# A change to a kernel

A Trainium2 kernel in Tile. Each change is traced through the code before it is run; then its result is given, and at the end why.

## The inputs

The reference program's inputs, by name, type and shape:

~~~text
L0_attn_x: float32 [8, 512, 128]
L0_attn_wavelengths: float32 [128]
L0_attn_phase_bias: float32 [128]
L0_attn_Wq: float32 [128, 128]
L0_attn_bq: float32 [128]
L0_attn_Wk: float32 [128, 128]
L0_attn_bk: float32 [128]
L0_attn_Wv: float32 [128, 128]
L0_attn_bv: float32 [128]
L0_attn_Wo: float32 [128, 128]
L0_attn_bo: float32 [128]
L0_ffn_gate_w: float32 [8, 128]
L0_ffn_expert_w: float32 [8, 128, 128]
L1_attn_W_in: float32 [128, 512]
L1_attn_K_conv: float32 [4, 1, 256]
L1_attn_b_conv: float32 [256]
L1_attn_W_x: float32 [128, 96]
L1_attn_W_dt: float32 [64, 256]
L1_attn_b_dt: float32 [256]
L1_attn_A_log: float32 [256, 16]
L1_attn_D: float32 [256]
L1_attn_W_out: float32 [256, 128]
L1_attn_b_out: float32 [128]
L1_ffn_sim_matrix: float32 [128, 16]
L1_ffn_gates: float32 [16]
L1_ffn_q_proj: float32 [16, 128, 64]
L1_ffn_k_proj: float32 [16, 128, 64]
L1_ffn_v_proj: float32 [16, 128, 64]
L1_ffn_o_proj: float32 [16, 64, 128]
~~~

## The kernel

This version passes the check below. Parts that the changes do not touch are left out, as marked.

~~~python
import math
from contextlib import ExitStack
import concourse.bass as bass
import concourse.tile as tile
from concourse import mybir
from concourse._compat import with_exitstack
from concourse.masks import make_identity
F32 = mybir.dt.float32
FR = mybir.dt.float32r
BF = mybir.dt.bfloat16
I32 = mybir.dt.int32
AF = mybir.ActivationFunctionType
ALU = mybir.AluOpType
AX = mybir.AxisListType
P = 128
EPS = 1e-5
EXP_LN = "natural_log_exp_and_others"
ROUND = 12582912.0
TWO_PI = 2.0 * math.pi
HALF_DOWN = 0.49999997
MOE_ACT = (1, 3, 5, 7)
QKV_ACT = (1, 3, 5, 7)
PART_BUFS, HS_BUFS, DA_BUFS = 3, 3, 3
LN_BUFS = dict(xn=1, xnT=1, xp=2)
GROUPS = ((0, 1, 2, 3), (4, 5, 6, 7))
WAVE, PHASE, BQ, BK, BV, BCONV, DSKIP, ALOG, NCOLS = 0, 1, 2, 3, 4, 5, 7, 9, 41
BO, BOUT, GATES, WAVER, BDT, KCONV, NROWS = 0, 128, 256, 272, 400, 656, 1680
# ... lines 28 to 45 left out
):
    nc = tc.nc
    B, S, C = x_in.shape
    J = S // P
    NE0 = gate_w.shape[1]
    NE1 = sim_w.shape[1]
    HD1 = 64
    W3 = 3 * HD1
    NH = 2
    NS = 16
    DTR = 64
    const = ctx.enter_context(tc.tile_pool(name="const", bufs=1))
    small = ctx.enter_context(tc.tile_pool(name="small", bufs=2))
    dram = ctx.enter_context(tc.tile_pool(name="dram", bufs=2, space=bass.MemoryType.DRAM))
    f32 = lambda ap: ap.bitcast(F32)
    since, fence = [], [None]
    def behind(i, name):
        tc.add_manual_dep(
            i.ins,
            name,
            mybir.DependencyInfo(mybir.DependencyClass.NoSync, mybir.DependencyReason.DATA),
            reason="table order",
        )
    def act(*args, **kwargs):
        i = nc.scalar.activation(*args, **kwargs)
        if fence[0] is not None:
            behind(i, fence[0])
        since.append(i.ins.name)
    def other_table(calls):
        for args, kwargs in calls:
            i = nc.scalar.activation(*args, **kwargs)
            for name in since:
                behind(i, name)
            since[:] = [i.ins.name]
        keep_exp_ln()
    def keep_exp_ln():
        i = nc.scalar.preload_act_table_set(EXP_LN)
        for name in since:
            behind(i, name)
        since[:] = []
        fence[0] = i.ins.name
    def weave(parts):
        steps = []
        for i, (start, end, n, gen) in enumerate(parts):
            steps += [(start + (end - start) * k / n, i, gen) for k in range(n)]
        for _, _, gen in sorted(steps, key=lambda v: v[:2]):
            next(gen)
        for _, _, _, gen in parts:
            for _ in gen:
                raise AssertionError("a step too many")
    xs = [const.tile([P, J, C], F32, tag=f"x{b}", name=f"x{b}") for b in range(B)]
    def load_x(b):
        nc.sync.dma_start(xs[b], x_in[b].rearrange("(j p) c -> p j c", p=P))
    def load(pool, name, src, tag=None):
        t = pool.tile(list(src.shape), F32, tag=tag or name, name=name)
        nc.sync.dma_start(t, src)
        return t
# ... lines 103 to 105 left out
    ident = const.tile([P, P], F32, tag="ident", name="ident")
    make_identity(nc, ident)
    ident_bf = const.tile([P, P], BF, tag="ident_bf", name="ident_bf")
    nc.vector.tensor_copy(ident_bf, ident)
    ones = const.tile([P, P], F32, tag="ones", name="ones")
    nc.gpsimd.memset(ones, 1.0)
    half_pi = const.tile([P, 1], F32, tag="half_pi", name="half_pi")
    nc.gpsimd.memset(half_pi, math.pi / 2)
    mask = const.tile([P, P], BF, tag="mask", name="mask")
# ... lines 115 to 118 left out
    rank_i = small.tile([P, NE1], I32, tag="rank_i", name="rank_i", bufs=1)
    nc.gpsimd.iota(rank_i, pattern=[[-1, NE1]], base=NE1, channel_multiplier=0)
    rank = const.tile([P, NE1], F32, tag="rank", name="rank")
    nc.vector.tensor_copy(rank, rank_i)
    def split_into(hi, lo, src):
        nc.scalar.copy(hi, src)
        nc.vector.tensor_sub(lo, src, f32(hi))
    def parts_of(pool, shape, name):
        return [pool.tile(shape, FR, tag=f"{name}_{i}", name=f"{name}_{i}") for i in ("hi", "lo")]
    def split(pool, src, name):
        both = parts_of(pool, list(src.shape), name)
        split_into(*both, src)
        return both
    def product3(out, lhs, rhs, first=True, final=True):
        for k, (a, b) in enumerate(((0, 0), (0, 1), (1, 0))):
            nc.tensor.matmul(out, lhsT=lhs[a], rhs=rhs[b], start=first and k == 0, stop=final and k == 2)
    def rsqrt(v, name, up=0):
        n = v.shape[1]
        y = small.tile([P, n], F32, tag=f"rs_y{n}", name=f"y_{name}")
        a = small.tile([P, n], F32, tag=f"rs_a{n}", name=f"a_{name}")
        act(a, v, AF.Ln, scale=float(2.0 ** (2 * up)))
        act(y, a, AF.Exp, scale=-0.5)
        if up:
            nc.vector.tensor_scalar_mul(y, y, float(2.0**up))
        nc.vector.tensor_mul(a, v, y)
        nc.vector.scalar_tensor_tensor(a, a, -0.5, y, ALU.mult, ALU.mult)
        nc.vector.scalar_tensor_tensor(y, a, 1.5, y, ALU.add, ALU.mult)
        return y
    def ln_scales(g, name):
        n = len(g) * J
        tile_of = lambda tag, *more: small.tile([P, n, *more], F32, tag=f"{tag}{n}", name=f"{tag}_{name}")
# ... lines 150 to 165 left out
    def normed(lnp, b, i, scales, name, pt):
        x, (rstd, off, _) = xs[b], scales
        xn = lnp.tile([P, J, C], F32, tag="xn", name=f"xn_{name}", bufs=LN_BUFS["xn"])
# ... lines 169 to 179 left out
    def normed_whole(lnp, psum, b, i, scales, name, kind=""):
        pt = psum("tr", [P, S], f"ptx_{name}")
        normed(lnp, b, i, scales, name, pt)
        xnT = lnp.tile([P, S], F32, tag=f"xnT{kind}", name=f"xnT_{name}", bufs=LN_BUFS[f"xnT{kind}"])
        nc.scalar.copy(xnT, pt)
        return xnT
    def halves_of(lnp, xnT, name, kind=""):
        xp = [lnp.tile([P, S], FR, tag=f"x{i}{kind}", name=f"x{i}_{name}", bufs=LN_BUFS[f"xp{kind}"]) for i in "hl"]
        nc.scalar.copy(xp[0], xnT)
        nc.gpsimd.tensor_sub(xp[1], xnT, f32(xp[0]))
        return xp
    def tok(parts, j):
        return [t[:, j * P : (j + 1) * P] for t in parts]
    def bc(v, n):
        return v.unsqueeze(2).to_broadcast([P, v.shape[1], n])
    def gate_tile(tag, r, n, name):
        return small.tile([P, r, NE1], F32, tag=f"{tag}_{r}", name=f"{tag}_{name}", bufs=1)[:, :, :n]
    def first_max(lg, name):
        _, r, n = lg.shape
        m = small.tile([P, r], F32, tag=f"{name[:2]}m{r}", name=f"m_{name}", bufs=2)
        nc.vector.tensor_reduce(m, lg, AX.X, ALU.max)
        oh = gate_tile(f"{name[:2]}oh", r, n, name)
        nc.vector.tensor_tensor(oh, lg, bc(m, n), ALU.is_equal)
        rk = rank[:, NE1 - n :].unsqueeze(1).to_broadcast([P, r, n])
        nc.vector.tensor_mul(oh, oh, rk)
        top = small.tile([P, r], F32, tag=f"top_r{r}", name=f"r_{name}", bufs=2)
        nc.vector.tensor_reduce(top, oh, AX.X, ALU.max)
        nc.vector.tensor_tensor(oh, rk, bc(top, n), ALU.is_equal)
        return m, oh
    def top2(lg, name):
        m1, oh1 = first_max(lg, f"t1{name}")
        rest = gate_tile("rest", lg.shape[1], lg.shape[2], name)
        nc.vector.scalar_tensor_tensor(rest, oh1, -1e30, lg, ALU.mult, ALU.add)
        m2, oh2 = first_max(rest, f"t2{name}")
        return m1, oh1, m2, oh2
    MOE_STEPS = 1 + 2 * J + 1
    def moe_gates(pool, psum, g, name, held):
        scales = ln_scales(g, name)
        yield
        r = len(g) * J
        lg = gate_tile("lg", r, NE0, name)
        xnTs = []
        for i, b in enumerate(g):
            xnT = normed_whole(pool, psum, b, i, scales, f"{name}{b}")
            pl = psum("tr", [P, J, NE0], f"pl_{name}{b}")
            for j in range(J):
                nc.tensor.matmul(pl[:, j, :], lhsT=xnT[:, j * P : (j + 1) * P], rhs=gw, start=True, stop=True)
            nc.scalar.copy(lg[:, i * J : (i + 1) * J, :], pl)
            xnTs.append(xnT)
            yield
        m1, oh1, m2, oh2 = top2(lg, name)
        e = small.tile([P, r], F32, tag=f"moe_e{r}", name=f"e_{name}")
        nc.vector.tensor_sub(e, m2, m1)
        act(e, e, AF.Exp)
        s = small.tile([P, r], F32, tag=f"moe_r{r}", name=f"s_{name}")
        nc.vector.tensor_scalar(s, e, 1.0, 2.0, ALU.add, ALU.mult)
        nc.vector.reciprocal(s, s)
        nc.vector.tensor_mul(e, e, s)
        nc.vector.tensor_mul(oh1, oh1, bc(s, NE0))
        nc.vector.tensor_mul(oh2, oh2, bc(e, NE0))
        w = small.tile([P, r, NE0], F32, tag=f"moe_w{r}", name=f"w_{name}", bufs=2)
        nc.vector.tensor_add(w, oh1, oh2)
        for i, b in enumerate(g):
            held[name[:2], b] = xnTs[i], w[:, i * J : (i + 1) * J, :]
        yield
    def moe(pool, psum, b, name, held):
        x = xs[b]
        xnT, w = held.pop((name[:2], b))
        xp = halves_of(pool, xnT, name)
        yield
        sums = {}
        half = NE0 // 2
        for h in range(2):
            for j in range(J):
# ... lines 254 to 257 left out
                for i in range(half):
                    k = h * half + i
                    if k in MOE_ACT:
                        if k not in sums:
                            sums[k] = pool.tile(
# ... lines 263 to 275 left out
    PHASE_STEPS = 5 + 2 * J
    def scales_of(g, name, held):
        scales = ln_scales(g, name)
        for i, b in enumerate(g):
            held[name[:2], b] = i, scales
        yield
    def phase_attention(pool, psum, b, held):
        xnT = normed_whole(pool, psum, b, *held.pop(("pa", b)), f"pa{b}", "a")
        xp = halves_of(pool, xnT, f"pa{b}", "a")
        yield
        angles = []
        for i in range(2):
            pq = psum("mm", [P, S], f"pq_{b}_{i}")
            product3(pq, [t[:, i, :] for t in wqk], xp)
            turn = pool.tile([P, S], F32, tag="turn", name=f"turn_{b}_{i}")
            nc.scalar.activation(turn, pq, AF.Identity, bias=shift[:, i : i + 1])
            n = pool.tile([P, S], F32, tag="whole", name=f"n_{b}_{i}", bufs=1)
            nc.vector.tensor_scalar(n, turn, ROUND, ROUND, ALU.add, ALU.subtract)
            f = pool.tile([P, S], F32, tag="frac", name=f"f_{b}_{i}", bufs=2)
            nc.vector.tensor_sub(f, turn, n)
            nc.vector.tensor_scalar(f, f, HALF_DOWN, -HALF_DOWN, ALU.min, ALU.max)
            a = pool.tile([P, S], F32, tag="absf", name=f"a_{b}_{i}", bufs=2)
# ... lines 298 to 303 left out
        vo = pool.tile([P, J, C + 1], F32, tag="vo", name=f"vo_{b}")
# ... lines 305 to 307 left out
        hi = pool.tile([P, 4, S], FR, tag="trig_hi", name=f"trig_hi_{b}")
        lo = pool.tile([P, 4, S], FR, tag="trig_lo", name=f"trig_lo_{b}")
# ... lines 310 to 321 left out
        eT = pool.tile([P, J, S], F32, tag="eT", name=f"eT_{b}")
        for j in range(J):
            pc = psum("mm", [P, S], f"pc_{b}_{j}")
            for i in range(2):
                product3(
# ... lines 327 to 331 left out
                )
            act(eT[:, j, :], pc, AF.Exp, scale=1.0 / math.sqrt(P))
            yield
        for q in range(J):
            pz = psum("acc", [P, C + 1], f"pz_{b}_{q}")
            for j in range(J):
                nc.tensor.matmul(
                    pz, lhsT=eT[:, j, q * P : (q + 1) * P], rhs=vo[:, j, :], start=j == 0, stop=j == J - 1
                )
            r = small.tile([P, 1], F32, tag="pa_r", name=f"par_{b}_{q}")
            nc.vector.reciprocal(r, pz[:, C : C + 1])
            nc.vector.scalar_tensor_tensor(xs[b][:, q, :], pz[:, :C], r, xs[b][:, q, :], ALU.mult, ALU.add)
            yield
    QKV_STEPS = 1 + NE1 // 2 * 2 + 1
    ATT_STEPS = 1 + 2 * J + NE1 // 2 + 1
    def expert_gates(pool, psum, g, name, held):
        scales = ln_scales(g, name)
        rstd, _, cv = scales
        r = len(g) * J
        ss = small.tile([P, r], F32, tag=f"ea_ss{r}", name=f"ss_{name}")
        nc.vector.tensor_mul(ss, rstd, rstd)
        nc.vector.tensor_mul(ss, ss, cv)
        nc.vector.tensor_scalar_max(ss, ss, 1e-24)
        rn = rsqrt(ss, f"ea_{name}", up=20)
        yield
        lg = gate_tile("lg", r, NE1, name)
        xnTs = []
        for i, b in enumerate(g):
            rows = slice(i * J, (i + 1) * J)
            xnT = normed_whole(pool, psum, b, i, scales, f"{name}{b}")
            pl = psum("tr", [P, J, NE1], f"pl_{name}{b}")
            for j in range(J):
                nc.tensor.matmul(pl[:, j, :], lhsT=xnT[:, j * P : (j + 1) * P], rhs=simn, start=True, stop=True)
            nc.vector.tensor_mul(lg[:, rows, :], pl, bc(rn[:, rows], NE1))
            xnTs.append(xnT)
            yield
        nc.vector.tensor_sub(lg, lg, sg.unsqueeze(1).to_broadcast([P, r, NE1]))
        m1, oh1, _, oh2 = top2(lg, name)
        gm = small.tile([P, r], F32, tag=f"gm{r}", name=f"gm_{name}")
        nc.vector.tensor_scalar_max(gm, m1, 0.0)
        off = small.tile([P, r], F32, tag=f"off{r}", name=f"off_{name}")
        nc.vector.tensor_scalar(off, m1, 0.0, None, ALU.is_le)
        nc.vector.tensor_add(oh1, oh1, oh2)
        nc.vector.tensor_mul(oh1, oh1, bc(off, NE1))
        nc.vector.scalar_tensor_tensor(oh1, lg, 0.0, oh1, ALU.is_gt, ALU.add)
        rw = small.tile([P, r, NE1], F32, tag=f"rw{r}", name=f"rw_{name}", bufs=2)
        nc.vector.scalar_tensor_tensor(rw, lg, 0.0, bc(gm, NE1), ALU.max, ALU.subtract)
        act(rw, rw, AF.Exp)
        nc.vector.tensor_mul(rw, rw, oh1)
        rs = small.tile([P, r], F32, tag=f"rs{r}", name=f"rs_{name}")
        nc.vector.tensor_reduce(rs, rw, AX.X, ALU.add)
        nc.vector.reciprocal(rs, rs)
        nc.vector.tensor_mul(rw, rw, bc(rs, NE1))
        yield
        n = len(g)
        rw2 = pool.tile([P, J, n, 2, NE1], F32, tag="xn", name=f"rw2_{name}", bufs=LN_BUFS["xn"])
        of_batch = lambda k: rw2[:, :, :, k, :].rearrange("p j i e -> p i j e")
        rw4 = rw.rearrange("p (i j) e -> p i j e", j=J)
        nc.vector.tensor_copy(of_batch(0).bitcast(FR), rw4)
        nc.vector.tensor_sub(of_batch(1), rw4, of_batch(0))
        prw = psum("tr", [n * 2 * NE1, S], f"prw_{name}")
        for j in range(J):
            nc.tensor.transpose(
                prw[:, j * P : (j + 1) * P], rw2[:, j].rearrange("p i k e -> p (i k e)"), ident
            )
        rwT = pool.tile([n * 2 * NE1, S], FR, tag="rwT", name=f"rwT_{name}")
        nc.scalar.copy(rwT, prw)
        for i, b in enumerate(g):
            held[name[:2], b] = xnTs[i], rw[:, i * J : (i + 1) * J, :], (rwT, i * 2 * NE1)
        yield
    def expert_qkv(pool, psum, b, name, held):
        xnT, rw, rwT = held[name[:2], b]
        xp = halves_of(pool, xnT, name)
        yield
        qkv = pool.tile([P, J, W3], F32, tag="qkv", name=f"qkv_{name}")
        sums = None
        for h in range(NE1 // 2):
            parts = None
            for j in range(J):
                pp = psum("mm", [P, 2, W3], f"pp_{name}_{j}_{h}")
                product3(
                    pp.rearrange("p e w -> p (e w)"),
                    tok(xp, j),
                    [t[:, h * 2 * W3 : (h + 1) * 2 * W3] for t in pw],
                )
                if h in QKV_ACT:
                    if parts is None:
                        parts = [
                            pool.tile([P, J, W3], F32, tag="part", name=f"part_{name}_{h}_{i}", bufs=PART_BUFS)
                            for i in range(2)
                        ]
                    for i in range(2):
                        k = 2 * h + i
                        nc.scalar.activation(parts[i][:, j, :], pp[:, i, :], AF.Copy, scale=rw[:, j, k : k + 1])
                else:
                    for i in range(2):
                        k = 2 * h + i
                        if k == 0:
                            nc.vector.tensor_scalar_mul(qkv[:, j, :], pp[:, i, :], rw[:, j, k : k + 1])
                        else:
                            nc.vector.scalar_tensor_tensor(
                                qkv[:, j, :], pp[:, i, :], rw[:, j, k : k + 1], qkv[:, j, :], ALU.mult, ALU.add
                            )
                if j == 1:
                    yield
            if parts is not None:
                if sums is None:
                    sums = pool.tile([P, J, W3], F32, tag="sums", name=f"sums_{name}", bufs=1)
                    nc.gpsimd.tensor_add(sums, parts[0], parts[1])
                else:
                    nc.gpsimd.tensor_add(sums, sums, parts[0])
                    nc.gpsimd.tensor_add(sums, sums, parts[1])
            yield
        vv = pool.tile([P, J, 2, HD1], F32, tag="vv", name=f"vv_{name}", bufs=1)
        nc.gpsimd.tensor_add(
            vv,
            qkv[:, :, 2 * HD1 :].unsqueeze(2).to_broadcast([P, J, 2, HD1]),
            sums[:, :, 2 * HD1 :].unsqueeze(2).to_broadcast([P, J, 2, HD1]),
        )
        nc.gpsimd.tensor_add(qkv[:, :, : 2 * HD1], qkv[:, :, : 2 * HD1], sums[:, :, : 2 * HD1])
        held[name[:2], b] = qkv, vv, rwT
        yield
    def expert_attend(pool, psum, b, name, held, store):
        x = xs[b]
        qkv, vv, (rwT, r0) = held.pop((name[:2], b))
        own = slice(r0, r0 + 2 * NE1)
        qkT = pool.tile([HD1, 2, S], F32, tag="qkT", name=f"qkT_{name}", bufs=1)
        for i in range(2):
            pt = psum("tr", [HD1, S], f"pqk_{name}_{i}")
            for j in range(J):
                nc.tensor.transpose(pt[:, j * P : (j + 1) * P], qkv[:, j, i * HD1 : (i + 1) * HD1], ident)
            nc.scalar.activation(qkT[:, i, :], pt, AF.Copy, scale=1.0 if i else 1.0 / math.sqrt(HD1))
        yield
        den = small.tile([P, J], F32, tag="den", name=f"den_{name}")
        pat = psum("acc", [P, S], f"pat_{name}")
        for q in range(J):
            n = (q + 1) * P
            psc = psum("mm", [P, S], f"psc_{name}_{q}")
            nc.tensor.matmul(psc[:, :n], lhsT=qkT[:, 0, q * P : n], rhs=qkT[:, 1, :n], start=True, stop=False)
            nc.tensor.matmul(psc[:, q * P : n], lhsT=ident_bf, rhs=mask, start=False, stop=True)
            nm = small.tile([P, 1], F32, tag="nm", name=f"nm_{name}_{q}")
            nc.vector.tensor_reduce(nm, psc[:, :n], AX.X, ALU.max, negate=True)
            s = pool.tile([P, S], F32, tag="s", name=f"s_{name}_{q}")
# ... lines 475 to 479 left out
            sT = pool.tile([P, S], F32, tag="sT", name=f"sT_{name}_{q}")
# ... lines 481 to 490 left out
        atT = pool.tile([P, S], F32, tag="atT", name=f"atT_{name}", bufs=1)
        nc.scalar.copy(atT, pat)
        nc.vector.tensor_scalar_mul(den, den, 2.0)
        nc.vector.reciprocal(den, den)
        po = psum("acc", [P, J, C], f"po_{name}")
        for m in range(NE1 // 2):
            pm = psum("mm", [P, S], f"pm_{name}_{m}")
            nc.tensor.matmul(pm, lhsT=sel[own, m, :], rhs=rwT[own], start=True, stop=True)
            mixed = pool.tile([P, S], F32, tag="mixed", name=f"mixed_{name}_{m}", bufs=3)
            nc.vector.tensor_mul(mixed, pm, atT)
            for j in range(J):
                nc.tensor.matmul(
                    po[:, j, :],
                    lhsT=mixed[:, j * P : (j + 1) * P],
                    rhs=ow[:, m, :],
                    start=(m, j) == (0, 0),
                    stop=(m, j) == (NE1 // 2 - 1, J - 1),
                    skip_group_check=True,
                )
            yield
        for j in range(J):
            nc.vector.scalar_tensor_tensor(
                x[:, j, :], po[:, j, :], den[:, j : j + 1], x[:, j, :], ALU.mult, ALU.add
            )
        if store:
            nc.sync.dma_start(out[b].rearrange("(j p) c -> p j c", p=P), x)
        yield
    PRE_STEPS = 1 + 8 + 4 + 2 + 1 + 2
    SCAN_STEPS = NS * NH
    POST_STEPS = 1 + NH + J + 1
    def scan_prepare(pool, psum, b, held):
        xpad = [pool.tile([P, S + 4], FR, tag=f"xpad{i}", name=f"xpad{i}_{b}", bufs=1) for i in range(2)]
        for t in xpad:
            nc.gpsimd.memset(f32(t)[:, 0:1], 0.0)
            nc.gpsimd.memset(f32(t)[:, S + 1 :], 0.0)
        pt = psum("tr", [P, S], f"ptx_ss{b}")
        normed(pool, b, *held.pop(("ss", b)), f"ss{b}", pt)
        xp = [t[:, 1 : S + 1] for t in xpad]
        nc.scalar.copy(xp[0], pt)
        nc.vector.tensor_sub(xp[1], pt, f32(xp[0]))
        yield
        u = pool.tile([P, NH, S], F32, tag="u", name=f"u_{b}", bufs=1)
        for h in range(NH):
            px = psum("mm", [P, S], f"px_{b}_{h}")
            for k in range(4):
                product3(
# ... lines 537 to 544 left out
        z = pool.tile([P, J, NH * P], F32, tag="z", name=f"z_{b}")
# ... lines 546 to 553 left out
        br = pool.tile([P, S], FR, tag="br", name=f"br_{b}")
        nc.scalar.copy(br, pbc)
        nc.vector.tensor_sub(br[32 : 32 + NS], pbc[32 : 32 + NS], f32(br[32 : 32 + NS]))
        cr = pool.tile([P, S], F32, tag="cr", name=f"cr_{b}", bufs=1)
        nc.scalar.copy(cr[64 : 64 + NS], pbc[64 : 64 + NS])
        cd = dram.tile([NS, S], F32, tag="cd", name=f"cd_{b}")
# ... lines 560 to 563 left out
        dr = pool.tile([P, S], FR, tag="cr", name=f"dr_{b}", bufs=1)
# ... lines 565 to 569 left out
        dl = pool.tile([P, NH, S], F32, tag="dl", name=f"dl_{b}")
        du = pool.tile([P, NH, S], F32, tag="du", name=f"du_{b}")
        held[b] = u, z, dl, du, br, cd
        for h in range(NH):
# ... lines 574 to 578 left out
            e = pool.tile([P, S], F32, tag="sp_e", name=f"spe_{b}_{h}", bufs=1)
            w = pool.tile([P, S], F32, tag="sp_w", name=f"spw_{b}_{h}", bufs=1)
            nc.scalar.activation(e, pz, AF.Abs)
            act(e, e, AF.Exp, scale=-1.0)
            nc.scalar.activation(w, e, AF.Identity, bias=ones[:, 0:1])
            nc.vector.scalar_tensor_tensor(e, w, -1.0, e, ALU.add, ALU.subtract)
            l = w
            act(l, w, AF.Ln)
            nc.vector.scalar_tensor_tensor(l, pz, 0.0, l, ALU.max, ALU.add)
            nc.gpsimd.tensor_sub(dl[:, h, :], l, e)
            nc.gpsimd.tensor_mul(du[:, h, :], dl[:, h, :], u[:, h, :])
            yield
    def scan_states(pool, psum, b, held):
        u, z, dl, du, br, cd = held[b]
        ys = [psum("acc", [P, 2, NH * P], f"ys_{b}_{i}") for i in range(2)]
        held[b] = z, ys
        for j in range(J):
            for h in range(NH):
                nc.tensor.matmul(
                    ys[j // 2][:, j % 2, h * P : (h + 1) * P],
                    lhsT=u[:, h, j * P : (j + 1) * P],
                    rhs=dskip[:, h, :],
                    start=(j % 2, h) == (0, 0),
                    stop=False,
                    skip_group_check=True,
                )
        for n in range(NS):
            cn = pool.tile([P, S], F32, tag="cn", name=f"cn_{b}_{n}", bufs=3)
            nc.sync.dma_start(cn, cd[n : n + 1, :].to_broadcast([P, S]))
            hs = pool.tile([P, NH, S], F32, tag="hs", name=f"hs_{b}_{n}", bufs=HS_BUFS)
            for h in range(NH):
                db = psum("mm", [P, S], f"db_{b}_{n}_{h}")
                nc.tensor.matmul(
                    db, lhsT=eyeb[:, n : n + 1].to_broadcast([P, P]), rhs=br, start=True, stop=True
                )
                da = pool.tile([P, S], F32, tag="da", name=f"da_{b}_{n}_{h}", bufs=DA_BUFS)
                act(da, dl[:, h, :], AF.Exp, scale=a_neg[:, h * NS + n : h * NS + n + 1])
                nc.vector.tensor_mul(db, db, du[:, h, :])
                nc.vector.tensor_tensor_scan(hs[:, h, :], da, db, 0.0, ALU.mult, ALU.add)
                if h == 0:
                    yield
            nc.gpsimd.tensor_mul(hs, hs, cn.unsqueeze(1).to_broadcast([P, NH, S]))
            for j in range(J):
                for h in range(NH):
                    nc.tensor.matmul(
                        ys[j // 2][:, j % 2, h * P : (h + 1) * P],
                        lhsT=hs[:, h, j * P : (j + 1) * P],
                        rhs=ident,
                        is_transpose=True,
                        start=False,
                        stop=(n, j % 2, h) == (NS - 1, 1, 1),
                        skip_group_check=True,
                    )
            yield
    def scan_finish(pool, psum, b, held):
        z, ys = held.pop(b)
        for i in range(2):
            nc.vector.tensor_mul(z[:, 2 * i : 2 * i + 2, :], ys[i], z[:, 2 * i : 2 * i + 2, :])
        yield
        yzT = []
        for h in range(NH):
            pt = psum("tr", [P, S], f"pyz_{b}_{h}")
            for j in range(J):
                nc.tensor.transpose(pt[:, j * P : (j + 1) * P], z[:, j, h * P : (h + 1) * P], ident)
            yzT.append(pool.tile([P, S], F32, tag=("sp_e", "sp_w")[h], name=f"yzT_{b}_{h}", bufs=1))
            nc.scalar.copy(yzT[h], pt)
            yield
        po = psum("tr", [P, J, C], f"pso_{b}")
        nc.tensor.matmul(
            po, lhsT=ones2, rhs=bout.unsqueeze(1).to_broadcast([2, J, C]), start=True, stop=False, skip_group_check=True
        )
        for j in range(J):
            for h in range(NH):
                nc.tensor.matmul(
                    po[:, j, :],
                    lhsT=yzT[h][:, j * P : (j + 1) * P],
                    rhs=wout[:, h, :],
                    start=False,
                    stop=(j, h) == (J - 1, NH - 1),
                    skip_group_check=True,
                )
            yield
        nc.vector.tensor_add(xs[b], po, xs[b])
        yield
    MOE_T, PHASE_T, EXPERT_T, SCAN_T = 8.0, 12.0, 32.0, 44.0
    def moe_parts(pool, psum, t, g, name, held):
        parts = [(t - 2.5 * MOE_T, t - 0.2 * MOE_T, len(g) + 2, moe_gates(pool, psum, g, name, held))]
        for i, b in enumerate(g):
            parts.append((t + (i - 0.5) * MOE_T, t + (i + 1) * MOE_T, MOE_STEPS, moe(pool, psum, b, f"{name}{b}", held)))
        return parts
    def phase_parts(pool, psum, t, b, held):
        gen = phase_attention(pool, psum, b, held)
        return [(t - 1.7 * PHASE_T, t - 0.4 * PHASE_T, 5, gen), (t, t + PHASE_T, PHASE_STEPS - 5, gen)]
    def expert_parts(pool, psum, t, g, name, held, store):
        parts = [(t - 1.5 * EXPERT_T, t - 0.2 * EXPERT_T, len(g) + 3, expert_gates(pool, psum, g, name, held))]
        for i, b in enumerate(g):
            tb, nb = t + i * EXPERT_T, f"{name}{b}"
            parts.append((tb - 0.1 * EXPERT_T, tb + EXPERT_T, QKV_STEPS, expert_qkv(pool, psum, b, nb, held)))
            parts.append(
                (tb + 1.2 * EXPERT_T, tb + 2.2 * EXPERT_T, ATT_STEPS, expert_attend(pool, psum, b, nb, held, store))
            )
        return parts
    def scan_parts(pool, psum, t, b, held):
        return [
            (t - 0.98 * SCAN_T, t - 0.2 * SCAN_T, PRE_STEPS, scan_prepare(pool, psum, b, held)),
            (t, t + SCAN_T, SCAN_STEPS, scan_states(pool, psum, b, held)),
            (t + SCAN_T, t + 1.4 * SCAN_T, POST_STEPS, scan_finish(pool, psum, b, held)),
        ]
    cols = load(const, "cols", cols_in)
    const2 = ctx.enter_context(tc.tile_pool(name="const2", bufs=1))
    first = ExitStack()
    const1 = first.enter_context(tc.tile_pool(name="const1", bufs=1))
    ROWS1 = WAVER + P
    ps0 = tc.tile_pool(name="ps0", bufs=1, space=bass.MemoryType.PSUM)
    with tc.tile_pool(name="stage1", bufs=1) as stage, ps0 as pool0:
        ew = split(const1, load(stage, "ew", expert_w), "ew")
        for b in range(1, B):
            load_x(b)
        rows = stage.tile([P, ROWS1], F32, tag="rows", name="rows")
# ... lines 698 to 700 left out
        inv_row = stage.tile([P, P], F32, tag="inv_row", name="inv_row")
# ... lines 702 to 704 left out
        wqk_raw = stage.tile([P, 2, P], F32, tag="wqk_raw", name="wqk_raw")
        nc.vector.tensor_mul(wqk_raw, wa[:, 0:2, :], inv_row.unsqueeze(1).to_broadcast([P, 2, P]))
        wqk = split(const1, wqk_raw, "wqk")
        inv_w = const.tile([P, 1], F32, tag="inv_w", name="inv_w")
        nc.vector.tensor_scalar_add(inv_w, cols[:, WAVE : WAVE + 1], 1e-8)
        nc.vector.reciprocal(inv_w, inv_w)
        shift = const.tile([P, 2], F32, tag="shift", name="shift")
# ... lines 712 to 716 left out
        pvo = pool0.tile([P, 2, P], F32, tag="pvo", name="pvo")
# ... lines 718 to 721 left out
        wvo = const1.tile([P, P], F32, tag="wvo", name="wvo")
        nc.vector.tensor_copy(wvo, pvo[:, 0, :])
        bvo = const1.tile([P, P], F32, tag="bvo", name="bvo")
        nc.vector.tensor_add(bvo, pvo[:, 1, :], rows[:, BO : BO + P])
        simn = const.tile([P, NE1], F32, tag="simn", name="simn")
        sq = small.tile([P, NE1], F32, tag="sq", name="sq")
        nc.vector.tensor_mul(sq, simw, simw)
        pn = pool0.tile([P, NE1], F32, tag="pn", name="pn")
        nc.tensor.matmul(pn, lhsT=ones, rhs=sq, start=True, stop=True)
        nrm = small.tile([P, NE1], F32, tag="nrm", name="nrm")
# ... lines 732 to 735 left out
        sg = const.tile([P, NE1], F32, tag="sg", name="sg")
        act(sg, rows[:, GATES : GATES + NE1], AF.Exp, scale=-1.0)
        nc.vector.tensor_scalar_add(sg, sg, 1.0)
        nc.vector.reciprocal(sg, sg)
        a_neg = const.tile([P, NH * NS], F32, tag="a_neg", name="a_neg")
        act(a_neg, cols[:, ALOG : ALOG + NH * NS], AF.Exp)
        nc.vector.tensor_scalar_mul(a_neg, a_neg, -1.0)
        sel = const.tile([P, NE1 // 2, P], FR, tag="sel", name="sel")
        eye2 = stage.tile([P, NE1], F32, tag="eye2", name="eye2")
        nc.vector.tensor_reduce(eye2, ident.rearrange("r (a e) -> r e a", e=NE1), AX.X, ALU.add)
        nc.vector.tensor_copy(
            sel.rearrange("e m (i d) -> e (m i) d", i=2), eye2.unsqueeze(2).to_broadcast([P, NE1, HD1])
        )
        eyeb = const.tile([P, NS], FR, tag="eyeb", name="eyeb")
        nc.vector.tensor_add(eyeb, ident[:, :NS], ident[:, 32 : 32 + NS])
        dskip = const.tile([P, NH, P], F32, tag="dskip", name="dskip")
        for h in range(NH):
            nc.vector.tensor_scalar_mul(dskip[:, h, :], ident, cols[:, DSKIP + h : DSKIP + h + 1])
        ones2 = const.tile([2, P], FR, tag="ones2", name="ones2")
        nc.vector.tensor_copy(ones2, ones[:2])
# ... lines 756 to 760 left out
    bdt = const2.tile([2, NH * P], FR, tag="bdt", name="bdt")
    bout = const2.tile([2, C], FR, tag="bout", name="bout")
    ow = const2.tile([P, NE1 // 2, C], F32, tag="ow", name="ow")
    wout = const2.tile([P, NH, C], F32, tag="wout", name="wout")
    WEIGHT_STEPS = 6 + 1 + 4 + 1
    def weights(stage):
# ... lines 767 to 776 left out
        for k in range(4):
            tap = stage.tile([P, NH * P], F32, tag="tap", name=f"tap{k}")
# ... lines 779 to 784 left out
        wx2 = stage.tile([P, 2 * P], F32, tag="wx2", name="wx2")
# ... lines 786 to 789 left out
        wdt_raw = stage.tile([P, NH * P], F32, tag="wdt", name="wdt")
# ... lines 791 to 793 left out
        row = stage.tile([1, NH * P + C], F32, tag="row", name="row")
        nc.sync.dma_start(row[:, : NH * P], rows_in[:, BDT : BDT + NH * P])
        nc.sync.dma_start(row[:, NH * P :], rows_in[:, BOUT : BOUT + C])
        hi = stage.tile([1, NH * P + C], F32, tag="row_hi", name="row_hi")
        nc.scalar.copy(hi.bitcast(FR), row)
        nc.vector.tensor_sub(row.bitcast(FR), row, hi)
        for dst, cs in ((bdt, slice(0, NH * P)), (bout, slice(NH * P, NH * P + C))):
            nc.sync.dma_start(f32(dst[0:1, :]), hi[:, cs])
            nc.sync.dma_start(f32(dst[1:2, :]), row[:, cs])
        yield
    psp = ctx.enter_context(tc.tile_pool(name="ps", bufs=1, space=bass.MemoryType.PSUM))
    PSUM_BUFS = dict(mm=4, tr=2, acc=2)
    def psum(tag, shape, name):
        return psp.tile(shape, F32, tag=tag, name=name, bufs=PSUM_BUFS[tag])
    with tc.tile_pool(name="one", bufs=2) as pool, tc.tile_pool(name="stage2", bufs=1) as stage:
        LN_BUFS.update(xn=2, xnT=4, xp=2, xnTa=2, xpa=1)
        parts, held, t = [], {}, 0.0
        for g in GROUPS:
            parts += moe_parts(pool, psum, t + g[0] * MOE_T, g, "ma", held)
        t += B * MOE_T
        parts.append((t, t + 4 * PHASE_T, WEIGHT_STEPS, weights(stage)))
        for g in GROUPS:
            tg = t + g[0] * PHASE_T
            parts.append((tg - 1.8 * PHASE_T, tg, 1, scales_of(g, "pa", held)))
            for b in g:
                parts += phase_parts(pool, psum, t + b * PHASE_T, b, held)
        t += B * PHASE_T
        for g in GROUPS:
            parts += moe_parts(pool, psum, t + g[0] * MOE_T, g, "mb", held)
        weave(parts)
    first.close()
    with tc.tile_pool(name="two", bufs=2) as pool:
        LN_BUFS.update(xn=1, xnT=4, xp=2)
        parts, held, t = [], {}, 0.0
        for g in GROUPS:
            parts += expert_parts(pool, psum, t + g[0] * EXPERT_T, g, "ea", held, False)
        t += (B + 1.2) * EXPERT_T
        for g in GROUPS:
            tg = t + g[0] * SCAN_T
            parts.append((tg - 1.1 * SCAN_T, tg, 1, scales_of(g, "ss", held)))
            for b in g:
                parts += scan_parts(pool, psum, t + b * SCAN_T, b, held)
        t += (B + 0.5) * SCAN_T
        for g in GROUPS:
            parts += expert_parts(pool, psum, t + g[0] * EXPERT_T, g, "eb", held, True)
        weave(parts)
def _layouts(i):
    import numpy as np
    a = {k: np.asarray(v) for k, v in i.items()}
    halves = lambda v: v.reshape(2, 128, -1).transpose(1, 0, 2).reshape(128, -1)
    p = "L1_attn_"
    w = {c: a[f"L0_attn_W{c}"] for c in "qkvo"}
    return {
        "x_in": a["L0_attn_x"],
        "gate_w": a["L0_ffn_gate_w"].T,
        "expert_w": a["L0_ffn_expert_w"].transpose(2, 0, 1).reshape(128, -1),
        "wqkvo": np.stack([w["q"].T, w["k"].T, w["v"], w["o"].T], axis=1),
        "proj_w": np.concatenate([a[f"L1_ffn_{c}_proj"] for c in "qkv"], axis=2).transpose(1, 0, 2).reshape(128, -1),
        "o_w": a["L1_ffn_o_proj"].reshape(8, 128, 128).transpose(1, 0, 2),
        "sim_w": a["L1_ffn_sim_matrix"],
        "in_w": a[p + "W_in"],
        "x_w": a[p + "W_x"],
        "dt_w": a[p + "W_dt"],
        "out_w": a[p + "W_out"].reshape(2, 128, 128).transpose(1, 0, 2),
        "cols_in": np.concatenate(
            [a[f"L0_attn_{c}"].reshape(128, 1) for c in ("wavelengths", "phase_bias", "bq", "bk", "bv")]
            + [halves(a[p + c]) for c in ("b_conv", "D", "A_log")],
            axis=1,
        ),
        "rows_in": np.concatenate(
            [a["L0_attn_bo"], a[p + "b_out"], a["L1_ffn_gates"], a["L0_attn_wavelengths"], a[p + "b_dt"]]
            + [a[p + "K_conv"].reshape(-1)]
        ).reshape(1, -1),
    }
def kernel(**inputs):
# ... lines 869 to 873 left out
    for name, v in _layouts(inputs).items():
        v = np.ascontiguousarray(v)
        arrays[f"{name}_dram"] = v
        args.append(
            nc.dram_tensor(f"{name}_dram", v.shape, mybir.dt.from_np(v.dtype), kind="ExternalInput").ap()
        )
    shape = inputs["L0_attn_x"].shape
    args.append(nc.dram_tensor("out_dram", shape, F32, kind="ExternalOutput").ap())
# ... lines 882 to 885 left out
~~~

## The check

Each version is built for the chip and then run in the instruction-level simulator with its race detector on. The run must end, and the outputs must be finite and agree with the reference within bounds. A version can fail by a data race, a semaphore race, a deadlock, NaN or inf, wrong values, a read of memory that it has not written, or a refusal by the build. The simulator fills memory that was never written with NaN and refuses most reads of bytes that still belong to an earlier tile. Tile gives a tile its slot at its first write; tiles of one tag take their slots in the order in which the code first writes them, while other ready work may be reordered; a deadlock over slots is found when the kernel is built.

## Change 1, to the kernel above

~~~diff
--- before.py
+++ after.py
@@ -23,6 +23,8 @@
 PART_BUFS, HS_BUFS, DA_BUFS = 3, 3, 3
 LN_BUFS = dict(xn=1, xnT=1, xp=2)
 GROUPS = ((0, 1, 2, 3), (4, 5, 6, 7))
+BEFORE = (((0, 1), (-1.5, -0.98)), ((2, 3), (0.02, 1.02)), ((4, 5), (2.02, 3.02)), ((6, 7), (4.02, 5.02)))
+BEHIND = (((0, 1), (2.4, 3.2)), ((2, 3), (4.4, 5.2)), ((4, 5), (6.4, 6.95)), ((6,), (7.5,)), ((7,), (8.34,)))
 WAVE, PHASE, BQ, BK, BV, BCONV, DSKIP, ALOG, NCOLS = 0, 1, 2, 3, 4, 5, 7, 9, 41
 BO, BOUT, GATES, WAVER, BDT, KCONV, NROWS = 0, 128, 256, 272, 400, 656, 1680
 @with_exitstack
@@ -193,7 +195,7 @@
     def bc(v, n):
         return v.unsqueeze(2).to_broadcast([P, v.shape[1], n])
     def gate_tile(tag, r, n, name):
-        return small.tile([P, r, NE1], F32, tag=f"{tag}_{r}", name=f"{tag}_{name}", bufs=1)[:, :, :n]
+        return small.tile([P, r, n], F32, tag=tag, name=f"{tag}_{name}", bufs=1)
     def first_max(lg, name):
         _, r, n = lg.shape
         m = small.tile([P, r], F32, tag=f"{name[:2]}m{r}", name=f"m_{name}", bufs=2)
@@ -333,7 +335,7 @@
             act(eT[:, j, :], pc, AF.Exp, scale=1.0 / math.sqrt(P))
             yield
         for q in range(J):
-            pz = psum("acc", [P, C + 1], f"pz_{b}_{q}")
+            pz = psum(("acc", "ys")[q % 2], [P, C + 1], f"pz_{b}_{q}")
             for j in range(J):
                 nc.tensor.matmul(
                     pz, lhsT=eT[:, j, q * P : (q + 1) * P], rhs=vo[:, j, :], start=j == 0, stop=j == J - 1
@@ -358,7 +360,7 @@
         xnTs = []
         for i, b in enumerate(g):
             rows = slice(i * J, (i + 1) * J)
-            xnT = normed_whole(pool, psum, b, i, scales, f"{name}{b}")
+            xnT = normed_whole(pool, psum, b, i, scales, f"{name}{b}", name[1])
             pl = psum("tr", [P, J, NE1], f"pl_{name}{b}")
             for j in range(J):
                 nc.tensor.matmul(pl[:, j, :], lhsT=xnT[:, j * P : (j + 1) * P], rhs=simn, start=True, stop=True)
@@ -374,33 +376,33 @@
         nc.vector.tensor_add(oh1, oh1, oh2)
         nc.vector.tensor_mul(oh1, oh1, bc(off, NE1))
         nc.vector.scalar_tensor_tensor(oh1, lg, 0.0, oh1, ALU.is_gt, ALU.add)
-        rw = small.tile([P, r, NE1], F32, tag=f"rw{r}", name=f"rw_{name}", bufs=2)
+        rw = gate_tile("rest", r, NE1, f"e{name}")
         nc.vector.scalar_tensor_tensor(rw, lg, 0.0, bc(gm, NE1), ALU.max, ALU.subtract)
         act(rw, rw, AF.Exp)
         nc.vector.tensor_mul(rw, rw, oh1)
         rs = small.tile([P, r], F32, tag=f"rs{r}", name=f"rs_{name}")
         nc.vector.tensor_reduce(rs, rw, AX.X, ALU.add)
         nc.vector.reciprocal(rs, rs)
-        nc.vector.tensor_mul(rw, rw, bc(rs, NE1))
-        yield
         n = len(g)
-        rw2 = pool.tile([P, J, n, 2, NE1], F32, tag="xn", name=f"rw2_{name}", bufs=LN_BUFS["xn"])
-        of_batch = lambda k: rw2[:, :, :, k, :].rearrange("p j i e -> p i j e")
-        rw4 = rw.rearrange("p (i j) e -> p i j e", j=J)
-        nc.vector.tensor_copy(of_batch(0).bitcast(FR), rw4)
-        nc.vector.tensor_sub(of_batch(1), rw4, of_batch(0))
-        prw = psum("tr", [n * 2 * NE1, S], f"prw_{name}")
+        rwj = small.tile([P, J, n, NE1], F32, tag=f"rw{r}", name=f"rw_{name}", bufs=2)
+        nc.vector.tensor_mul(
+            rwj.rearrange("p j i e -> p i j e"),
+            rw.rearrange("p (i j) e -> p i j e", j=J),
+            rs.rearrange("p (i j) -> p i j", j=J).unsqueeze(3).to_broadcast([P, n, J, NE1]),
+        )
+        yield
+        prw = psum("tr", [n * NE1, S], f"prw_{name}")
         for j in range(J):
-            nc.tensor.transpose(
-                prw[:, j * P : (j + 1) * P], rw2[:, j].rearrange("p i k e -> p (i k e)"), ident
-            )
-        rwT = pool.tile([n * 2 * NE1, S], FR, tag="rwT", name=f"rwT_{name}")
+            nc.tensor.transpose(prw[:, j * P : (j + 1) * P], rwj[:, j].rearrange("p i e -> p (i e)"), ident)
+        rwT = pool.tile([n * NE1, S], F32, tag="xn", name=f"rwT_{name}", bufs=LN_BUFS["xn"])
         nc.scalar.copy(rwT, prw)
+        rwd = dram.tile([n * NE1, S], F32, tag=f"rwd{name[1]}", name=f"rwd_{name}")
+        nc.sync.dma_start(rwd, rwT)
         for i, b in enumerate(g):
-            held[name[:2], b] = xnTs[i], rw[:, i * J : (i + 1) * J, :], (rwT, i * 2 * NE1)
+            held[name[:2], b] = xnTs[i], rwj[:, :, i, :], rwd[i * NE1 : (i + 1) * NE1]
         yield
     def expert_qkv(pool, psum, b, name, held):
-        xnT, rw, rwT = held[name[:2], b]
+        xnT, rw, rwd = held[name[:2], b]
         xp = halves_of(pool, xnT, name)
         yield
         qkv = pool.tile([P, J, W3], F32, tag="qkv", name=f"qkv_{name}")
@@ -449,12 +451,11 @@
             sums[:, :, 2 * HD1 :].unsqueeze(2).to_broadcast([P, J, 2, HD1]),
         )
         nc.gpsimd.tensor_add(qkv[:, :, : 2 * HD1], qkv[:, :, : 2 * HD1], sums[:, :, : 2 * HD1])
-        held[name[:2], b] = qkv, vv, rwT
+        held[name[:2], b] = qkv, vv, rwd
         yield
     def expert_attend(pool, psum, b, name, held, store):
         x = xs[b]
-        qkv, vv, (rwT, r0) = held.pop((name[:2], b))
-        own = slice(r0, r0 + 2 * NE1)
+        qkv, vv, rwd = held.pop((name[:2], b))
         qkT = pool.tile([HD1, 2, S], F32, tag="qkT", name=f"qkT_{name}", bufs=1)
         for i in range(2):
             pt = psum("tr", [HD1, S], f"pqk_{name}_{i}")
@@ -494,9 +495,12 @@
         nc.vector.reciprocal(den, den)
         po = psum("acc", [P, J, C], f"po_{name}")
         for m in range(NE1 // 2):
-            pm = psum("mm", [P, S], f"pm_{name}_{m}")
-            nc.tensor.matmul(pm, lhsT=sel[own, m, :], rhs=rwT[own], start=True, stop=True)
-            mixed = pool.tile([P, S], F32, tag="mixed", name=f"mixed_{name}_{m}", bufs=3)
+            pm = pool.tile([P, S], F32, tag="pm", name=f"pm_{name}_{m}", bufs=3)
+            for i in range(2):
+                nc.sync.dma_start(
+                    pm[i * HD1 : (i + 1) * HD1], rwd[2 * m + i : 2 * m + i + 1].to_broadcast([HD1, S])
+                )
+            mixed = pool.tile([P, S], F32, tag="mixed", name=f"mixed_{name}_{m}", bufs=2)
             nc.vector.tensor_mul(mixed, pm, atT)
             for j in range(J):
                 nc.tensor.matmul(
@@ -517,7 +521,7 @@
         yield
     PRE_STEPS = 1 + 8 + 4 + 2 + 1 + 2
     SCAN_STEPS = NS * NH
-    POST_STEPS = 1 + NH + J + 1
+    POST_STEPS = NH + J + 1
     def scan_prepare(pool, psum, b, held):
         xpad = [pool.tile([P, S + 4], FR, tag=f"xpad{i}", name=f"xpad{i}_{b}", bufs=1) for i in range(2)]
         for t in xpad:
@@ -529,7 +533,7 @@
         nc.scalar.copy(xp[0], pt)
         nc.vector.tensor_sub(xp[1], pt, f32(xp[0]))
         yield
-        u = pool.tile([P, NH, S], F32, tag="u", name=f"u_{b}", bufs=1)
+        u = pool.tile([P, NH, S], F32, tag="u", name=f"u_{b}")
         for h in range(NH):
             px = psum("mm", [P, S], f"px_{b}_{h}")
             for k in range(4):
@@ -590,51 +594,54 @@
             yield
     def scan_states(pool, psum, b, held):
         u, z, dl, du, br, cd = held[b]
-        ys = [psum("acc", [P, 2, NH * P], f"ys_{b}_{i}") for i in range(2)]
-        held[b] = z, ys
-        for j in range(J):
-            for h in range(NH):
+        held[b] = z
+        for h in range(NH):
+            ys = psum("ys", [P, J, P], f"ys_{b}_{h}")
+            for j in range(J):
                 nc.tensor.matmul(
-                    ys[j // 2][:, j % 2, h * P : (h + 1) * P],
+                    ys[:, j, :],
                     lhsT=u[:, h, j * P : (j + 1) * P],
                     rhs=dskip[:, h, :],
-                    start=(j % 2, h) == (0, 0),
+                    start=j == 0,
                     stop=False,
                     skip_group_check=True,
                 )
-        for n in range(NS):
-            cn = pool.tile([P, S], F32, tag="cn", name=f"cn_{b}_{n}", bufs=3)
-            nc.sync.dma_start(cn, cd[n : n + 1, :].to_broadcast([P, S]))
-            hs = pool.tile([P, NH, S], F32, tag="hs", name=f"hs_{b}_{n}", bufs=HS_BUFS)
-            for h in range(NH):
-                db = psum("mm", [P, S], f"db_{b}_{n}_{h}")
-                nc.tensor.matmul(
-                    db, lhsT=eyeb[:, n : n + 1].to_broadcast([P, P]), rhs=br, start=True, stop=True
-                )
-                da = pool.tile([P, S], F32, tag="da", name=f"da_{b}_{n}_{h}", bufs=DA_BUFS)
-                act(da, dl[:, h, :], AF.Exp, scale=a_neg[:, h * NS + n : h * NS + n + 1])
-                nc.vector.tensor_mul(db, db, du[:, h, :])
-                nc.vector.tensor_tensor_scan(hs[:, h, :], da, db, 0.0, ALU.mult, ALU.add)
-                if h == 0:
-                    yield
-            nc.gpsimd.tensor_mul(hs, hs, cn.unsqueeze(1).to_broadcast([P, NH, S]))
-            for j in range(J):
-                for h in range(NH):
+            for m in range(NS // 2):
+                cn = pool.tile([P, 2, S], F32, tag="cn", name=f"cn_{b}_{h}_{m}", bufs=2)
+                nc.sync.dma_start(
+                    cn, cd[2 * m : 2 * m + 2, :].rearrange("n s -> (n s)").unsqueeze(0).to_broadcast([P, 2 * S])
+                )
+                hs = pool.tile([P, 2, S], F32, tag="hs", name=f"hs_{b}_{h}_{m}", bufs=HS_BUFS)
+                for i in range(2):
+                    n = 2 * m + i
+                    db = psum("mm", [P, S], f"db_{b}_{n}_{h}")
                     nc.tensor.matmul(
-                        ys[j // 2][:, j % 2, h * P : (h + 1) * P],
-                        lhsT=hs[:, h, j * P : (j + 1) * P],
-                        rhs=ident,
-                        is_transpose=True,
-                        start=False,
-                        stop=(n, j % 2, h) == (NS - 1, 1, 1),
-                        skip_group_check=True,
+                        db, lhsT=eyeb[:, n : n + 1].to_broadcast([P, P]), rhs=br, start=True, stop=True
                     )
-            yield
+                    da = pool.tile([P, S], F32, tag="da", name=f"da_{b}_{n}_{h}", bufs=DA_BUFS)
+                    act(da, dl[:, h, :], AF.Exp, scale=a_neg[:, h * NS + n : h * NS + n + 1])
+                    nc.vector.tensor_mul(db, db, du[:, h, :])
+                    nc.vector.tensor_tensor_scan(hs[:, i, :], da, db, 0.0, ALU.mult, ALU.add)
+                    if i == 0:
+                        yield
+                nc.gpsimd.tensor_mul(hs, hs, cn)
+                for i in range(2):
+                    for j in range(J):
+                        nc.tensor.matmul(
+                            ys[:, j, :],
+                            lhsT=hs[:, i, j * P : (j + 1) * P],
+                            rhs=ident,
+                            is_transpose=True,
+                            start=False,
+                            stop=(m, i, j) == (NS // 2 - 1, 1, J - 1),
+                            skip_group_check=True,
+                        )
+                if m == NS // 2 - 1:
+                    zh = z[:, :, h * P : (h + 1) * P]
+                    nc.vector.tensor_mul(zh, ys, zh)
+                yield
     def scan_finish(pool, psum, b, held):
-        z, ys = held.pop(b)
-        for i in range(2):
-            nc.vector.tensor_mul(z[:, 2 * i : 2 * i + 2, :], ys[i], z[:, 2 * i : 2 * i + 2, :])
-        yield
+        z = held.pop(b)
         yzT = []
         for h in range(NH):
             pt = psum("tr", [P, S], f"pyz_{b}_{h}")
@@ -660,7 +667,8 @@
             yield
         nc.vector.tensor_add(xs[b], po, xs[b])
         yield
-    MOE_T, PHASE_T, EXPERT_T, SCAN_T = 8.0, 12.0, 32.0, 44.0
+    MOE_T, PHASE_T = 8.0, 12.0
+    SLOT_T = 115.0
     def moe_parts(pool, psum, t, g, name, held):
         parts = [(t - 2.5 * MOE_T, t - 0.2 * MOE_T, len(g) + 2, moe_gates(pool, psum, g, name, held))]
         for i, b in enumerate(g):
@@ -670,19 +678,20 @@
         gen = phase_attention(pool, psum, b, held)
         return [(t - 1.7 * PHASE_T, t - 0.4 * PHASE_T, 5, gen), (t, t + PHASE_T, PHASE_STEPS - 5, gen)]
     def expert_parts(pool, psum, t, g, name, held, store):
-        parts = [(t - 1.5 * EXPERT_T, t - 0.2 * EXPERT_T, len(g) + 3, expert_gates(pool, psum, g, name, held))]
-        for i, b in enumerate(g):
-            tb, nb = t + i * EXPERT_T, f"{name}{b}"
-            parts.append((tb - 0.1 * EXPERT_T, tb + EXPERT_T, QKV_STEPS, expert_qkv(pool, psum, b, nb, held)))
+        parts = [(t[0] - 0.2 * SLOT_T, t[0] - 0.04 * SLOT_T, len(g) + 3, expert_gates(pool, psum, g, name, held))]
+        for tb, b in zip(t, g):
+            nb = f"{name}{b}"
+            parts.append((tb - 0.03 * SLOT_T, tb + 0.36 * SLOT_T, QKV_STEPS, expert_qkv(pool, psum, b, nb, held)))
             parts.append(
-                (tb + 1.2 * EXPERT_T, tb + 2.2 * EXPERT_T, ATT_STEPS, expert_attend(pool, psum, b, nb, held, store))
+                (tb + 0.4 * SLOT_T, tb + 0.72 * SLOT_T, ATT_STEPS, expert_attend(pool, psum, b, nb, held, store))
             )
         return parts
     def scan_parts(pool, psum, t, b, held):
         return [
-            (t - 0.98 * SCAN_T, t - 0.2 * SCAN_T, PRE_STEPS, scan_prepare(pool, psum, b, held)),
-            (t, t + SCAN_T, SCAN_STEPS, scan_states(pool, psum, b, held)),
-            (t + SCAN_T, t + 1.4 * SCAN_T, POST_STEPS, scan_finish(pool, psum, b, held)),
+            (t - 0.24 * SLOT_T, t - 0.23 * SLOT_T, 1, scales_of((b,), "ss", held)),
+            (t - 0.22 * SLOT_T, t, PRE_STEPS, scan_prepare(pool, psum, b, held)),
+            (t, t + SLOT_T, SCAN_STEPS, scan_states(pool, psum, b, held)),
+            (t + SLOT_T, t + 1.12 * SLOT_T, POST_STEPS, scan_finish(pool, psum, b, held)),
         ]
     cols = load(const, "cols", cols_in)
     const2 = ctx.enter_context(tc.tile_pool(name="const2", bufs=1))
@@ -740,12 +749,6 @@
         a_neg = const.tile([P, NH * NS], F32, tag="a_neg", name="a_neg")
         act(a_neg, cols[:, ALOG : ALOG + NH * NS], AF.Exp)
         nc.vector.tensor_scalar_mul(a_neg, a_neg, -1.0)
-        sel = const.tile([P, NE1 // 2, P], FR, tag="sel", name="sel")
-        eye2 = stage.tile([P, NE1], F32, tag="eye2", name="eye2")
-        nc.vector.tensor_reduce(eye2, ident.rearrange("r (a e) -> r e a", e=NE1), AX.X, ALU.add)
-        nc.vector.tensor_copy(
-            sel.rearrange("e m (i d) -> e (m i) d", i=2), eye2.unsqueeze(2).to_broadcast([P, NE1, HD1])
-        )
         eyeb = const.tile([P, NS], FR, tag="eyeb", name="eyeb")
         nc.vector.tensor_add(eyeb, ident[:, :NS], ident[:, 32 : 32 + NS])
         dskip = const.tile([P, NH, P], F32, tag="dskip", name="dskip")
@@ -802,7 +805,7 @@
             nc.sync.dma_start(f32(dst[1:2, :]), row[:, cs])
         yield
     psp = ctx.enter_context(tc.tile_pool(name="ps", bufs=1, space=bass.MemoryType.PSUM))
-    PSUM_BUFS = dict(mm=4, tr=2, acc=2)
+    PSUM_BUFS = dict(mm=4, tr=2, acc=1, ys=1)
     def psum(tag, shape, name):
         return psp.tile(shape, F32, tag=tag, name=name, bufs=PSUM_BUFS[tag])
     with tc.tile_pool(name="one", bufs=2) as pool, tc.tile_pool(name="stage2", bufs=1) as stage:
@@ -823,19 +826,14 @@
         weave(parts)
     first.close()
     with tc.tile_pool(name="two", bufs=2) as pool:
-        LN_BUFS.update(xn=1, xnT=4, xp=2)
-        parts, held, t = [], {}, 0.0
-        for g in GROUPS:
-            parts += expert_parts(pool, psum, t + g[0] * EXPERT_T, g, "ea", held, False)
-        t += (B + 1.2) * EXPERT_T
-        for g in GROUPS:
-            tg = t + g[0] * SCAN_T
-            parts.append((tg - 1.1 * SCAN_T, tg, 1, scales_of(g, "ss", held)))
-            for b in g:
-                parts += scan_parts(pool, psum, t + b * SCAN_T, b, held)
-        t += (B + 0.5) * SCAN_T
-        for g in GROUPS:
-            parts += expert_parts(pool, psum, t + g[0] * EXPERT_T, g, "eb", held, True)
+        LN_BUFS.update(xn=1, xnTa=2, xnTb=2, xp=2)
+        parts, held = [], {}
+        for g, at in BEFORE:
+            parts += expert_parts(pool, psum, [v * SLOT_T for v in at], g, "ea", held, False)
+        for b in range(B):
+            parts += scan_parts(pool, psum, b * SLOT_T, b, held)
+        for g, at in BEHIND:
+            parts += expert_parts(pool, psum, [v * SLOT_T for v in at], g, "eb", held, True)
         weave(parts)
 def _layouts(i):
     import numpy as np
~~~

### Trace

**Step 1. Inventory, in the diff's order.**
- `BEFORE`, `BEHIND`: start times for expert layers "ea" and "eb", in units of `SLOT_T`.
- `gate_tile`: shape `[P, r, n]`, tag without r, one slot per tag.
- `phase_attention`: `pz` alternates PSUM tags `acc` and `ys`.
- `expert_gates`: xnT kind "a"/"b"; raw `rw` in tag `rest`; `rwj` in `rw{r}`; `rwT` F32 in tag `xn`; DRAM tile `rwd` in `rwda`/`rwdb`.
- `expert_qkv`: passes `rwd` on; tags `qkv`, `part`, `sums`, `vv` unchanged.
- `expert_attend`: `pm` becomes an SBUF tile (3 slots) filled by two DMAs; `mixed` gets 2 slots.
- `scan_prepare`: `u` gets 2 slots. `scan_states`: loop is h, m, i; one `ys` bank per h; `cn`, `hs` are `[P, 2, S]`. `scan_finish` loses its multiply and a step.
- Part times rescaled; `sel`, `eye2` removed; `PSUM_BUFS` has acc=1, ys=1; `LN_BUFS` has xnTa=2, xnTb=2; new drive loop.

**Step 2. Gate tiles.** NE0 and NE1 give `[16, 8]` in stage one and `[8, 16]` in stage two: 128 words either way. Does `rw` in tag `rest` overwrite a live tile? `rest` is last read by `first_max(rest, ...)`, which returns `oh2` in its own tile, before `act`'s input is written. The `lg` read in the ReLU line is another tag. Closed by `m1, oh1, _, oh2 = top2(lg, name)`.

**Step 3. Gate weights.** `rwj` is `[P, J, n, NE1]`; the multiply views both sides as p i j e. `rwj[:, :, i, :]` is `[P, J, 16]`, which `rw[:, j, k : k + 1]` indexes correctly. `prw` has rows (i e), 32 for two batches, and `rwd[i * NE1 : (i + 1) * NE1]` picks batch i. In attend, row `2 * m + i` fills partitions 64i to 64i+63. The old selection did the same with hi plus lo. Both `pm` halves are written before `tensor_mul(mixed, pm, atT)`, whose operands are now both SBUF starting at partition 0. The DRAM write and read are ordered through the tile `rwd`.

**Step 4. Scan.** Per h, `ys` is `[P, 4, 128]` F32, exactly 2 KiB, one bank. `start=j == 0` clears the bank's bits once; j = 1 to 3 find clear bits and overwrite, as the Trainium skill's PSUM page describes for groups with disjoint columns. Transposes then add with fp32 input; that page's never-accumulate rule is for 1- and 2-byte elements. For m = 0 states 0 and 1 enter, for m = 7 states 14 and 15; `stop` falls on the last. `cn` holds rows 2m and 2m+1 in (n s) order, matching `hs`. `zh` is multiplied at m = 7, before `ys` for h = 1 takes the slot. Steps: 2 × 8 × 2 = 32 = NS·NH. Finish: 2 + 4 + 1 = 7 = `POST_STEPS`. PSUM: 4 + 2 + 1 + 1 = 8 banks.

**Step 5. Batch order in x.** Attend "ea" for b = 5 ends at 3.02 + 0.72 = 3.74 and scan scales for 5 start at 4.76. Scan 1 finishes by 2.12, gates of "eb" (0, 1) start at 2.2. Scan 7 finishes by 8.12, gates of (7,) start at 8.14. Order holds. Tiles `xnTa`: (4, 5) written from 1.82, after batch 3's halves at 0.99. Tag `rw8` also has a free slot when needed.

**Step 6. Do two expert_qkv generators overlap?** Each spans tb − 0.03 to tb + 0.36 with 18 steps, 0.02167 apart. For "ea" 5, tb = 3.02: 2.99 to 3.38. For "eb" 1, tb = 3.2: 3.17 to 3.56. They overlap. In the old version successive spans were −0.1 to 1.0 of `EXPERT_T`, so the next started at 0.9, and its first ACT part (k = 3, 0.0611 apart) fell at 1.083, after the end of the former. That separation is gone here.

Step k = 0 is halves; h uses k = 1 + 2h and 2 + 2h; k = 17 is the tail. The woven order around the overlap:
- 3.228: "ea" 5, h = 5, first half: its two parts are first written.
- 3.235: "eb" 1, h = 1, first half (k = 3): its two parts are first written.
- 3.250: "ea" 5, h = 5 ends: adds into its `sums`.
- 3.257: "eb" 1, h = 1 ends: `sums = pool.tile(... tag="sums" ... bufs=1)` and `nc.gpsimd.tensor_add(sums, parts[0], parts[1])`.
- 3.315: "ea" 5, h = 7, first half: two more parts.
- 3.322: "eb" 1, h = 3, first half.
- 3.358: "ea" 5 tail: reads its `sums` for the last time.

**Step 7. Slots along that order.** `part` has `PART_BUFS` = 3 slots, unchanged. "ea" 5, h = 5 takes two; "eb" 1, h = 1 takes the third, then a second after the h = 5 adds. One slot is left. The two parts of "eb" 1 are freed only by the add into its own `sums`. That `sums` needs the single `sums` slot, held by "ea" 5 since h = 1 and freed only by its tail. The tail's reads need `nc.gpsimd.tensor_add(sums, sums, parts[0])` and the same for `parts[1]` of h = 7. Those parts need two slots, of which one is free: `parts[0]` gets it, and `parts[1]` waits.

`parts[0]` alone cannot be drained. Its add needs all four j, and each j sits behind work that includes the j = 0 write to `parts[1]`. Even if the scheduler lets `parts[0]` finish and be added first, is there an escape?

**Step 8. Correction to the last remark, tested.** Activations into `parts[0]` for j = 0 to 3 need only `pp` tiles of tag `mm`. Each `pp` is freed only after both i = 0 and i = 1 reads. With `parts[1]` slotless, four `pp` tiles (j = 0 to 3) stay live, filling exactly the four `mm` slots. `parts[0]` could then be complete, if no other `mm` tile is woven between. But the span from 3.315 holds j = 0, 1 and j = 2, 3 come at 3.337; between them "eb" 1 at 3.322 writes its h = 3 `pp` tiles, which precede j = 2 in the tag's order, and scan 3 writes `db` tiles too. The `mm` slots are occupied by j = 0 and 1, two left: the first two tiles of "eb" 1's h = 3. Those are freed by activations into parts of h = 3, which come after "ea" 5's `parts[1]` in tag `part`. So j = 2 of `parts[0]` never gets a bank. The cycle has no exit.

**Step 9. The rest.** "ea" 7 (tb 5.02) and "eb" 3 (tb 5.2) repeat the offset of 0.18. Attends of "ea" 5 (3.42 to 3.74) and "eb" 1 (3.6 to 3.92) also overlap, with `acc` at one slot; that follows later. Space: `u` +4 KiB, `cn` +2, `pm` +6, `mixed` −2, `rwT` −4, `sel` −4, gate and `rw` tiles about −3: no real growth. The omitted lines of `expert_attend` and `scan_prepare` do not touch `part` or `sums`, whose users are printed in `expert_qkv`.

**Step 10. Weighing.** Arithmetic, shapes and dependences hold. The slot cycle over `part`, `sums` and `mm` does not depend on timing, only on first-write order. The forecast is a deadlock over tile slots, met when the kernel is built.

Verdict before the run: it deadlocks (chance of passing: 6 in 100).

### Result

The version deadlocked.

~~~text
DeadlockException: Deadlock detected!
Tile xpad1_5_10132 (needed by I-10135, InstMemset from kernel.py::528) is waiting for a slot of tag 'xpad1' of pool 'two' (bufs=1); all of that tag's slots are held by xpad1_4_8689.
Tile xpad0_5_10131 (needed by I-10133, InstMemset from kernel.py::528) is waiting for a slot of tag 'xpad0' of pool 'two' (bufs=1); all of that tag's slots are held by xpad0_4_8688.
Tile xn_ea6_8840 (needed by I-8841, InstTensorScalarPtr from kernel.py::178) is waiting for a slot of tag 'xn' of pool 'two' (bufs=1); all of that tag's slots are held by xn_ss4_8695.
Tile ys_3_1_8326 (needed by I-8327, InstMatmult from kernel.py::601) is waiting for a slot of tag 'ys' of pool 'ps' (bufs=1); all of that tag's slots are held by ys_3_0_7608.
Tile pm_ea5_3_8493 (needed by I-8494, InstDMACopy from kernel.py::500) is waiting for a slot of tag 'pm' of pool 'two' (bufs=3); all of that tag's slots are held by pm_ea5_0_8420, pm_ea5_1_8444, pm_ea5_2_8466.
Tile sums_eb1_7998 (needed by I-7999, InstTensorTensor from kernel.py::442) is waiting for a slot of tag 'sums' of pool 'two' (bufs=1); all of that tag's slots are held by sums_ea5_7748.
Tile part_ea5_7_1_8077 (needed by I-8079, InstActivation from kernel.py::427) is waiting for a slot of tag 'part' of pool 'two' (bufs=3); all of that tag's slots are held by part_ea5_7_0_8076, part_eb1_1_0_7953, part_eb1_1_1_7954.
Tile cn_3_0_7_8235 (needed by I-8236, InstDMACopy from kernel.py::611) is waiting for a slot of tag 'cn' of pool 'two' (bufs=2); all of that tag's slots are held by cn_3_0_5_8063, cn_3_0_6_8158.
Tile pp_ea5_2_7_8100 (needed by I-8101, InstMatmult from kernel.py::136) is waiting for a slot of tag 'mm' of pool 'ps' (bufs=4); all of that tag's slots are held by pp_ea5_0_7_8072, pp_ea5_1_7_8080, pp_eb1_0_3_8086, pp_eb1_1_3_8094.
[cut]
~~~

## Trying a fix

Steps 6 to 8 found this fault. The message shows its cycle: `sums_eb1_7998` waits for `sums_ea5_7748`. `part_ea5_7_1_8077` waits behind both `part_eb1_1` tiles. `pp_ea5_2_7_8100` lacks an `mm` bank. Step 9's repeat, "ea" 7 with "eb" 3, also needs mending.

~~~diff
--- before.py
+++ after.py
@@ -25,5 +25,5 @@
 GROUPS = ((0, 1, 2, 3), (4, 5, 6, 7))
 BEFORE = (((0, 1), (-1.5, -0.98)), ((2, 3), (0.02, 1.02)), ((4, 5), (2.02, 3.02)), ((6, 7), (4.02, 5.02)))
-BEHIND = (((0, 1), (2.4, 3.2)), ((2, 3), (4.4, 5.2)), ((4, 5), (6.4, 6.95)), ((6,), (7.5,)), ((7,), (8.34,)))
+BEHIND = (((0, 1), (2.4, 3.4)), ((2, 3), (4.4, 5.4)), ((4, 5), (6.4, 6.95)), ((6,), (7.5,)), ((7,), (8.34,)))
 WAVE, PHASE, BQ, BK, BV, BCONV, DSKIP, ALOG, NCOLS = 0, 1, 2, 3, 4, 5, 7, 9, 41
 BO, BOUT, GATES, WAVER, BDT, KCONV, NROWS = 0, 128, 256, 272, 400, 656, 1680
~~~

"ea" 5 and 7 take their tails at 3.358 and 5.358; "eb" 1 and 3 now begin at 3.37 and 5.37, so no two `expert_qkv` bodies interleave, and their attends no longer overlap either. No slot count or space changes. "eb" 1 attends from 3.8 to 4.12, before the gates of (2, 3) at 4.2, but beside the "ea" gates of (6, 7). Left-out PSUM uses and faults later in the weave remain the risk. Chance of passing: 77 in 100.

The patched version passed the check.

The run confirms that separating the two pairs removes the deadlock, though the patched version was not run on a chip. The patch cures the fault and keeps the rest of the change. It gives up the overlap of the `expert_qkv` bodies, and that of the attends, of "ea" 5 with "eb" 1 and of "ea" 7 with "eb" 3. The shift of batch 3 was not tested alone. The margin is only from 3.358 to 3.37; "eb" 0 follows "ea" 4 as closely, and so do "eb" 2 after "ea" 6 and "eb" 3 after "ea" 7, so later retiming should recheck all four pairs.

## Why change 1 failed

The deciding rule comes from the check's description: tiles of one tag are first written in the order of the code, and a tile gets its slot at that write. A slot is free again only after the last access to its tile.

Before the change, successive spans overlapped only from 0.9 to 1.0 of `EXPERT_T`, and the later batch's first part came at 1.083. After it, "eb" 1 began at 3.17 while "ea" 5 ran to 3.358, with the slot counts of `part` and `sums` unchanged.

On a chip. The build stops while the instructions are being ordered, so no program exists and nothing reaches a chip.

The trace in hindsight. The forecast of a deadlock was right, and for the real cause: step 6 found the overlap, and steps 7 and 8 closed the cycle.

Step 2, "128 words either way", is false for the groups `(6,)` and `(7,)`: `[4, 16]` is 64 words, which is harmless. Step 8, "scan 3 writes `db` tiles too", is false for that interval: scan 3's steps fall at 3.3125 and 3.34375, outside 3.315 to 3.337. The four held `mm` slots contain no `db` tile.

Step 9 rested on left-out lines when it said that they do not touch `part` or `sums`. Its overlap of attends (3.6 before 3.74) is gone in the patched version, where batch 1's attend starts at 3.8. The repeat for batches 7 and 3 was never reached in a failing run, so that it would deadlock too is not shown.

To carry over. When start times of interleaved generators change, compute the spans of every pair that shares tags, and walk first writes against slots, above all where one holds a single-slot accumulator while the other holds tiles that only its own accumulator can drain.
